# A change to a kernel

A Trainium2 kernel in raw Bass. Each change is traced through the code before it is run; then its result is given, and at the end why.

## The inputs

The reference program's inputs, by name, type and shape:

~~~text
L0_attn_x: float32 [4, 1024, 128]
L0_attn_W_in: float32 [256, 128]
L0_attn_W_state: float32 [128, 128]
L0_attn_W_dt: float32 [128, 128]
L0_attn_b_dt: float32 [128]
L0_attn_A_log: float32 [128]
L0_attn_W_C: float32 [128, 128]
L0_attn_D: float32 [128]
L0_attn_W_out: float32 [128, 128]
L0_ffn_gate_w: float32 [128, 8]
L0_ffn_gate_b: float32 [8]
L0_ffn_w1: float32 [8, 128, 512]
L0_ffn_b1: float32 [8, 512]
L0_ffn_w2: float32 [8, 512, 128]
L0_ffn_b2: float32 [8, 128]
L0_ffn_ln_g: float32 [128]
L0_ffn_ln_b: float32 [128]
L1_attn_xw: float32 [128]
L1_attn_rW: float32 [128, 128]
L1_attn_kW: float32 [128, 128]
L1_attn_vW: float32 [128, 128]
L1_attn_gW: float32 [128, 128]
L1_attn_r_la: float32 [64, 128]
L1_attn_r_lb: float32 [128, 64]
L1_attn_r_ll: float32 [128]
L1_attn_k_la: float32 [64, 128]
L1_attn_k_lb: float32 [128, 64]
L1_attn_k_ll: float32 [128]
L1_attn_v_la: float32 [64, 128]
L1_attn_v_lb: float32 [128, 64]
L1_attn_v_ll: float32 [128]
L1_attn_g_la: float32 [64, 128]
L1_attn_g_lb: float32 [128, 64]
L1_attn_g_ll: float32 [128]
L1_attn_d_la: float32 [64, 128]
L1_attn_d_lb: float32 [128, 64]
L1_attn_d_ll: float32 [128]
L1_attn_ln_w: float32 [8]
L1_attn_ln_b: float32 [8]
L1_attn_oW: float32 [128, 128]
L1_attn_init_state: float32 [16, 8, 8]
L1_attn_u: float32 [128]
L1_ffn_wg: float32 [8, 128]
L1_ffn_w1: float32 [8, 256, 128]
L1_ffn_w3: float32 [8, 256, 128]
L1_ffn_w2: float32 [8, 128, 256]
~~~

## The kernel

This version passes the check below. Parts that the changes do not touch are left out, as marked.

~~~python
from contextlib import ExitStack
import concourse.bass as bass
from concourse import mybir
F32 = mybir.dt.float32
F32R = mybir.dt.float32r
I32 = mybir.dt.int32
AX = mybir.AxisListType
ALU = mybir.AluOpType
ACT = mybir.ActivationFunctionType
P = 128
D = 128
NB, SEQ = 4, 1024
TOK = NB * SEQ
TILE = 512
SUB = TILE // P
NT = TOK // TILE
PAIRS = NT // 2
E = 8
FF = 512
FI = 256
WIDE = FF + FF // P
assert 2 * FI == FF
HEADS, HD = 16, 8
LORA = 64
EPS = 1e-5
TEMP = 0.9
DT_MAX = 10.0
RATE_EPS = 1e-4
BIG = 3.0e38
TOP = 2
GROUPS = TOK // P
PARTS_OF = {"gelu": (4, 12, 12, 4), "swiglu": (8, 12, 8, 4)}
PARTS = 4
EARLY = 2
MOST = max(max(groups) for groups in PARTS_OF.values())
BODY = 4
UNROLL = 2
def tiles_of(groups):
    tiles = [(g * P * TOP + E * (P - 1)) // P for g in groups]
    tiles[-1] += -sum(tiles) % BODY
    return tiles
PLACES = P * max(sum(tiles_of(groups)) for groups in PARTS_OF.values())
MOST_TILES = max(max(tiles_of(groups)) for groups in PARTS_OF.values())
VECTORS = ["L0_attn_b_dt", "L0_attn_A_log", "L0_attn_D", "L1_attn_xw", "L1_attn_r_ll", "L1_attn_k_ll",
           "L1_attn_v_ll", "L1_attn_g_ll", "L1_attn_d_ll", "L1_attn_u"]
COL = {n: i for i, n in enumerate(VECTORS)}
COL_WG = len(VECTORS)
COL_LNW = COL_WG + E
COL_LNB = COL_LNW + 1
COLS = COL_LNB + 1
SQUARES = ["Wu", "Wgate", "Wstate", "Wdt", "WC", "Wout", "rW", "kW", "vW", "gW", "oW"]
LORAS = "rkvgd"
SQ = {n: i for i, n in enumerate(SQUARES)}
LA = {"r": (0, 0), "k": (0, 1), "v": (1, 0), "g": (1, 1), "d": (2, 0)}
class Steps:
    def __init__(self, eng, sem, before, held=None):
        self.eng, self.sem, self.before, self.held, self.n = eng, sem, before, held, 0
    def step(self, ins):
        ins.then_inc(self.sem, 1)
        self.n += 1
    def settle(self):
        self.eng.wait_ge(self.sem, self.before + self.n)
    def settle_apart(self):
        self.settle()
        self.eng.sem_inc(self.held, 1)
class Layer:
    def __init__(self, nc, ctx, name):
        self.nc, self.ctx, self.name, self.sems = nc, ctx, name, []
        ctx.callback(self.clear)
    def sb(self, name, shape, dt=F32):
        return self.ctx.enter_context(self.nc.sbuf_tensor(f"{self.name}_{name}", shape, dt))
    def bank(self, name):
        return self.ctx.enter_context(self.nc.psum_tensor(f"{self.name}_{name}", [P, TILE], F32))
    def sem(self, name):
        self.sems.append(self.nc.alloc_semaphore(name=f"{self.name}_{name}"))
        return self.sems[-1]
    def clear(self):
        self.nc.clear_and_free_semaphores(self.sems)
        self.nc.all_engine_barrier()
def row(ap):
    return ap.rearrange("(a n) -> a n", a=1)
def of_tile(x, t):
    return x[:, bass.ds(t * SUB, SUB), :]
def of_group(x, t, s):
    return x[:, bass.ds(t * SUB + s, 1), :].rearrange("p a d -> p (a d)")
def clear(eng, res, slots_x, p, later):
    tiles = tiles_of(PARTS_OF["gelu"])
    start = sum(tiles[:p])
    n = tiles[p] if p < PARTS - 1 else PLACES // P - start
    eng.dma_start(slots_x[start * P:(start + n) * P, :].rearrange("(t p) d -> p t d", p=P),
                  res["zeros"][:, :, :].broadcast_to([P, n, D])).then_inc(later[f"slots_zeroed{p}"], 16)
def setup(nc, ins, x, res, ident, slots_x, later):
    with ExitStack() as ctx:
        L = Layer(nc, ctx, "setup")
        first_in = L.sem("first_in")
        small_in = L.sem("small_in")
        ready = L.sem("ready")
        block = ctx.enter_context(nc.Block())
        FIRST = PARTS_OF["gelu"][0]
        SMALL = 16 * 7
        @block.sync
        def _(sp):
            tokens = ins["L0_attn_x"].rearrange("b (g p) d -> p (b g) d", p=P)
            def small(dst, src):
                sp.dma_start(dst, src).then_inc(small_in, 16)
            sp.dma_start(x[:, 0:FIRST, :], tokens[:, 0:FIRST, :]).then_inc(first_in, 16)
            small(ident[:, :], ins["const_ident"])
            small(res["gate0"][:, :], ins["L0_ffn_gate_w"])
            small(res["gate_bias"][:, :], row(ins["L0_ffn_gate_b"]).broadcast_to([P, E]))
            small(res["before"][:, :], ins["const_before"])
            small(res["tile_start"][:, :], ins["const_tile_start"])
            small(res["post_g"][:, :], row(ins["L0_ffn_ln_g"]).broadcast_to([P, D]))
            small(res["post_b"][:, :], row(ins["L0_ffn_ln_b"]).broadcast_to([P, D]))
            sp.wait_ge(ready, 1)
            clear(sp, res, slots_x, 0, later)
            sp.dma_start(x[:, FIRST:, :], tokens[:, FIRST:, :]).then_inc(later["x_in"], 16)
            clear(sp, res, slots_x, 1, later)
            sp.dma_start(res["w1"][:, :, 0:FF], ins["L0_ffn_w1"].rearrange("e d f -> d e f")).then_inc(later["gelu_in"], 16)
            sp.dma_start(res["w1"][:, :, FF:WIDE], ins["b1_columns"]).then_inc(later["gelu_in"], 16)
            sp.dma_start(res["w2"][:, :, :], ins["L0_ffn_w2"].rearrange("e (c p) d -> p (e c) d", p=P)).then_inc(later["gelu_in"], 16)
            sp.dma_start(res["bias"][:, :], ins["L0_ffn_b2"].rearrange("(a e) f -> a (e f)", a=1).broadcast_to([P, E * D])).then_inc(later["bias_in"], 16)
            sp.wait_ge(first_in, 16)
        @block.gpsimd
        def _(pool):
            pool.memset(res["zeros"][:, :, :], 0.0)
            pool.memset(res["ones"][:, :], 1.0).then_inc(ready, 1)
            pool.memset(res["replace"][:, :, :], BIG)
            pool.memset(res["neg_half"][:, :], -0.5)
            pool.memset(res["e_temp"][:, :], float(2.718281828459045 ** (1.0 / TEMP)))
            pool.memset(res["eps"][:, :], EPS)
            pool.memset(res["e_one"][:, :], 2.718281828459045)
            pool.wait_ge(small_in, SMALL)
            for n in ("post_g", "post_b"):
                pool.tensor_scalar_mul(res[n][:, :], res[n][:, :], 0.5)
QUARTERS = 4
ATTENTION_LOADS = 1 + 1 + 9 + 2 * len(LORAS) + 1 + 2 + len(VECTORS) + 1
def attention_loads(ins, res, block_diag, later):
    raw_sq, raw_la, raw_lb = (res[n] for n in ("raw_sq", "raw_la", "raw_lb"))
    raw_cols = raw_la[LORA:LORA + COLS, 2, :]
    loads = []
    def load(dst, src, sem="attention_in"):
        loads.append(lambda eng: eng.dma_start(dst, src).then_inc(later[sem], 16))
    load(block_diag[:, :], ins["const_block"])
    load(raw_sq[:, 0:2, :], ins["L0_attn_W_in"].rearrange("(a p) d -> p a d", p=P))
    for k, n in enumerate(("L0_attn_W_state", "L0_attn_W_dt", "L0_attn_W_C", "L0_attn_W_out", "L1_attn_rW",
                           "L1_attn_kW", "L1_attn_vW", "L1_attn_gW", "L1_attn_oW")):
        load(raw_sq[:, 2 + k, :], ins[n])
    for q in LORAS:
        pair, half = LA[q]
        load(raw_la[half * LORA:(half + 1) * LORA, pair, :], ins[f"L1_attn_{q}_la"])
        load(raw_lb[:, pair, half * LORA:(half + 1) * LORA], ins[f"L1_attn_{q}_lb"])
    load(res["state0"][:, :], ins["L1_attn_init_state"].rearrange("h i j -> (h i) j"))
    for c, n in ((COL_LNW, "L1_attn_ln_w"), (COL_LNB, "L1_attn_ln_b")):
        load(raw_cols[c:c + 1, :].rearrange("a (h j) -> a h j", j=HD),
             ins[n].rearrange("(a b j) -> a b j", a=1, b=1).broadcast_to([1, HEADS, HD]))
    for n in VECTORS:
        load(raw_cols[COL[n]:COL[n] + 1, :], row(ins[n]))
    load(raw_cols[COL_WG:COL_WG + E, :], ins["L1_ffn_wg"])
    assert len(loads) == ATTENTION_LOADS
    for first in range(0, E, E // QUARTERS):
        es, rows = slice(first, first + E // QUARTERS), slice(first * FI // P, (first + E // QUARTERS) * FI // P)
        for n, w in (("raw_s1", "L1_ffn_w1"), ("raw_s3", "L1_ffn_w3")):
            load(res[n][:, rows, :], ins[w][es].rearrange("e (c p) h -> p (e c) h", p=P), "swiglu_in")
        load(res["raw_s2"][:, es, :], ins["L1_ffn_w2"][es].rearrange("e h i -> h e i"), "swiglu_in")
    return loads
def attention_weights(nc, L, res, ident, block_diag, attention_in):
    raw_sq, raw_la, raw_lb = (res[n] for n in ("raw_sq", "raw_la", "raw_lb"))
    row_of_j = L.sb("row_of_j", [P, HD])
    t1, t2, t3 = (L.sb(n, [P, 1]) for n in ("t1", "t2", "t3"))
    weight_turned = L.sem("weight_turned")
    weight_copied = L.sem("weight_copied")
    acted, summed = L.sem("acted"), L.sem("summed")
    split, misc = L.sem("split"), L.sem("misc")
    jobs = [(raw_la[0:LORA + COLS, 2, :], res["laT"][:, 2, 0:LORA + COLS], LORA + COLS, P)]
    jobs += [(raw_la[:, k, :], res["laT"][:, k, :], P, P) for k in range(2)]
    jobs += [(raw_lb[:, k, :], res["lbT"][:, k, :], P, P) for k in range(2)]
    jobs += [(raw_lb[:, 2, 0:LORA], res["lbT"][0:LORA, 2, :], P, LORA)]
    jobs += [(raw_sq[:, k, :], res["sqT"][:, k, :], P, P) for k in range(len(SQUARES))]
    a_log = res["cols"][:, COL["L0_attn_A_log"]:COL["L0_attn_A_log"] + 1]
    place = lambda banks, k: banks[k // 4][0:jobs[k][3], (k % 4) * P:(k % 4) * P + jobs[k][2]]
    def transposes(pe, banks):
        assert len(jobs) <= 4 * len(banks)
        pe.wait_ge(attention_in, 16 * ATTENTION_LOADS)
        for k, (src, _dst, rows, _cols) in enumerate(jobs):
            pe.transpose(place(banks, k), src, ident[0:rows, 0:rows]).then_inc(weight_turned, 1)
    def copies(act, banks):
        for k, (_src, dst, _rows, _cols) in enumerate(jobs):
            act.wait_ge(weight_turned, min((k // 4 + 1) * 4, len(jobs)))
            act.copy(dst, place(banks, k)).then_inc(weight_copied, 1)
    def rates(act):
        act.wait_ge(weight_copied, 1)
        act.activation(t1[:, :], a_log, ACT.Abs).then_inc(acted, 1)
        act.wait_ge(acted, 1)
        act.activation(t2[:, :], t1[:, :], ACT.Exp, scale=-1.0).then_inc(acted, 1)
        act.wait_ge(acted, 2)
        act.activation(t3[:, :], t2[:, :], ACT.Ln, bias=1.0).then_inc(acted, 1)
        act.wait_ge(summed, 2)
        act.activation(res["floor"][:, :], res["neg_rate"][:, :], ACT.Exp, scale=DT_MAX).then_inc(acted, 1)
    def spreads(dve):
        dve.wait_ge(attention_in, 16 * ATTENTION_LOADS)
        dve.tensor_reduce(row_of_j[:, :], ident[:, :].rearrange("p (h j) -> p j h", j=HD), AX.X, ALU.add).then_inc(split, 1)
        dve.wait_ge(split, 1)
        for j in range(HD):
            dve.tensor_scalar(res["spread"][:, j, :], block_diag[:, :], row_of_j[:, j:j + 1], None, ALU.mult)
    def negated(dve):
        dve.wait_ge(acted, 3)
        dve.scalar_tensor_tensor(t1[:, :], a_log, 0.0, t3[:, :], ALU.max, ALU.add).then_inc(summed, 1)
        dve.wait_ge(summed, 1)
        dve.tensor_scalar(res["neg_rate"][:, :], t1[:, :], RATE_EPS, -1.0, ALU.add, ALU.mult).then_inc(summed, 1)
    def head_matrices(pool):
        pool.wait_ge(attention_in, 16 * ATTENTION_LOADS)
        pool.memset(res["sel"][:, :, :], 0.0).then_inc(misc, 1)
        pool.wait_ge(misc, 1)
        for j in range(HD):
            pool.tensor_copy(res["sel"][:, j, :].rearrange("p (h j) -> p h j", j=HD)[:, :, j],
                             block_diag[:, :].rearrange("p (h j) -> p h j", j=HD)[:, :, j]).then_inc(misc, 1)
        pool.tensor_scalar_mul(res["head_mean"][:, :], block_diag[:, :], 1.0 / HD).then_inc(misc, 1)
        pool.wait_ge(misc, 2 + HD)
        pool.tensor_tensor(res["head_centre"][:, :], ident[:, :], res["head_mean"][:, :], ALU.subtract).then_inc(misc, 1)
    return {"transposes": transposes, "copies": copies, "rates": rates, "spreads": spreads, "negated": negated, "head_matrices": head_matrices}
def mixture(nc, name, kind, x, res, ident, slots_x, slots_y, spare, begun=None, prefetch=(), block_diag=None, out=None):
    gelu = kind == "gelu"
    PART_GROUPS, PART_TILES = PARTS_OF[kind], tiles_of(PARTS_OF[kind])
    GROUP0 = [sum(PART_GROUPS[:p]) for p in range(PARTS + 1)]
    TILE0 = [sum(PART_TILES[:p]) for p in range(PARTS + 1)]
    NTILES = TILE0[PARTS]
    F = FF if gelu else FI
    CH = F // P
    PREFETCH_FROM = 4
    XT = 3
    QUADS = [g // SUB for g in PART_GROUPS]
    QUAD0 = [g // SUB for g in GROUP0]
    SET = BODY // 2
    ITERS = NTILES // BODY
    LAG, RING = (1, 2) if gelu else (2, 4)
    BANKS = BODY
    DIGITS = UNROLL * BODY
    assert ITERS * BODY == NTILES and E ** DIGITS <= 2 ** 24 and 2 * SET == BODY and LAG <= SET and LAG + BODY <= DIGITS
    upto = lambda p: TILE0[p] // BODY
    ROUND = 1.5 * 2 ** 23
    gate_w = res["gate0"][:, :] if gelu else res["cols"][:, COL_WG:COL_WG + E]
    base = res["e_temp"] if gelu else res["e_one"]
    with ExitStack() as ctx:
        L = Layer(nc, ctx, name)
# ... lines 245 to 248 left out
        G = object()
# ... lines 250 to 255 left out
        pos, taken, free = (each(n, G, E) for n in ("pos", "taken", "free"))
        place = each("place", TOP, G)
        own = each("own", TOP, G)
        picked = each("picked", TOP, G, E)
        index = [L.sb(f"index{p}", [P, TOP, PART_GROUPS[p]], I32) for p in range(PARTS)]
        xT = L.sb("xT", [P, XT, TILE])
        ended = L.sb("ended", [1, MOST_TILES, E])
# ... lines 263 to 271 left out
        st2, mv2, ve2, rstd2 = each("st2", G, 6), each("mv2", G, 2), each("ve2", G), each("rstd2", G)
        small = L.sb("back_small", [P, TOP * PART_GROUPS[0], D])
        halves = lambda t, g: [t[:, k * g:(k + 1) * g, :] for k in range(TOP)]
        back = [halves(small, PART_GROUPS[0]), [t[:, 0:PART_GROUPS[1], :] for t in spare],
                halves(xn, PART_GROUPS[2]), halves(small, PART_GROUPS[3])]
# ... lines 277 to 283 left out
        CW = [g * E for g in PART_GROUPS]
# ... lines 285 to 290 left out
        index_ready, table_ready = L.sem("index_ready"), L.sem("table_ready")
        sent = [L.sem(f"sent{p}") for p in range(PARTS)]
        loaded = L.sem("loaded")
        weights_ready = [L.sem(f"weights_ready{j}") for j in range(BODY)]
# ... lines 295 to 300 left out
        stored = [L.sem(f"stored{k}") for k in range(2)]
        came = [[[L.sem(f"came{p}_{q}_{k}") for k in range(TOP)] for q in range(QUADS[p])] for p in range(PARTS)]
        gates_ready = L.sem("gates_ready")
        lower_scaled = L.sem("lower_scaled")
# ... lines 305 to 311 left out
        SENT = [16 * g * TOP for g in PART_GROUPS]
        group = lambda t, p: t[:, GROUP0[p]:GROUP0[p + 1]]
        def run(eng, body, beside, breaks=(), prepare=lambda i: None):
            i = 0
            while i < ITERS:
                n = i
                while n < ITERS - 1 and n > 0 and n not in beside and (n == i or n not in breaks):
                    n += 1
                if i in breaks:
# ... lines 321 to 332 left out
        def _(sp):
            w1 = res["w1" if gelu else "s13"]
            used = hid_ready if gelu else h_ready
            def load(i):
                sp.dma_start(xs[:, bass.ds((i & 1) * BODY, BODY), :],
                             slots_x[bass.ds(i * (BODY * P), BODY * P), :].rearrange("(j p) d -> p j d", p=P)).then_inc(loaded, 16)
            def experts_of(i):
                word = sp.value_load(words[0:1, bass.ds(i, 1)], min_val=0, max_val=E ** DIGITS - 1)
                return [sp.snap((word >> (3 * (LAG + j))) & (E - 1), min_val=0, max_val=E - 1) for j in range(BODY)]
            def fill(j, e):
                sp.dma_start(weights[:, j, :], w1[:, bass.ds(e, 1), :].rearrange("p a f -> p (a f)")).then_inc(weights_ready[j], 16)
            def body(i, needs=None, loads=True):
# ... lines 345 to 349 left out
                if needs:
                    sp.wait_ge(sent[needs], SENT[needs])
                    sp.wait_ge(table_ready, needs + 1)
                if loads:
# ... lines 354 to 356 left out
                    load(i + 2)
            sp.wait_ge(sent[0], SENT[0])
            load(0)
            if weights_in:
# ... lines 361 to 388 left out
        def _(pe):
            def turn_tokens(p, q):
                n = QUAD0[p] + q
                pe.wait_ge(xn_ready, n + 1)
                if p >= EARLY:
                    pe.wait_ge(xt_copied, n)
                if p > EARLY and q == 0:
                    pe.wait_ge(index_ready, p)
                for s in range(SUB):
                    last = pe.transpose(early[p][q][:, s * P:(s + 1) * P], xn[:, n * SUB + s, :], ident[:, :])
                last.then_inc(xt_ps, 1)
            def logits(p, q):
                n = QUAD0[p] + q
                pe.wait_ge(xt_copied, QUAD0[p + 1] if counts[p] is side else n + 1)
                for s in range(SUB):
                    g = q * SUB + s
                    last = pe.matmul(counts[p][:, g * E:(g + 1) * E], xT[:, n % XT, s * P:(s + 1) * P], gate_w, start=True, stop=True)
                last.then_inc(xt_used, 1)
            def count_tokens(p):
                pe.wait_ge(mask_ready, p + 1)
                chosen = mask[p][:, :, :].rearrange("p g e -> p (g e)")
                w = CW[p]
                pe.matmul(counts[p][:, w:2 * w], res["before"][:, :], chosen, start=True, stop=True)
                pe.matmul(counts[p][:, 2 * w:3 * w], res["ones"][:, :], chosen, start=True, stop=True).then_inc(counted, 1)
            def turn_set(k, half, i, odd):
                pe.wait_ge(loaded, i * 16 + 16)
                pe.wait_ge(set_ready, k + 1)
                for j in range(SET):
                    last = pe.transpose(turn[:, j * P:(j + 1) * P], xs[:, odd * BODY + half * SET + j, :], ident[:, :])
                last.then_inc(turned, 1)
            def first_products(s, j, i):
                if j % SET == 0:
                    pe.wait_ge(set_ready, i * 2 + (j // SET + 2))
                pe.wait_ge(weights_ready[j], i * 16 + 16)
                pe.wait_ge(hid_ready, s + 1)
                for c in range(FF // P):
                    last = pe.matmul(hb[j][:, c * P:(c + 1) * P], weights[:, j, c * P:(c + 1) * P], xsT[j // SET][:, j % SET, :],
                                     start=True, stop=True)
                last.then_inc(h_ready, 1)
            def second_products(s, j, e):
                pe.wait_ge(hid_ready, s + (1 + BANKS))
                pe.wait_ge(y_done, s + 1)
                r, o = j % RING, ob[j % 2]
                w2 = res["w2" if gelu else "s2"][:, :, :].rearrange("p (e c) d -> p e c d", e=E)
                for c in range(CH):
                    last = pe.matmul(o[:, 0:D], hid[:, r, c * P:(c + 1) * P], w2[:, bass.ds(e, 1), c, :].rearrange("p a d -> p (a d)"),
                                     start=c == 0, stop=c == CH - 1)
                last.then_inc(out_ready, 1)
            def word_of(i):
                return pe.value_load(words[0:1, bass.ds(i, 1)], min_val=0, max_val=E ** DIGITS - 1)
            def body(i, first, last, beside, ready):
                word, u, odd = ready
                expert_of = lambda d: pe.snap((word >> (3 * (u * BODY + d))) & (E - 1), min_val=0, max_val=E - 1)
                for j in range(BODY):
# ... lines 443 to 445 left out
                    first_products(s, j, i)
                    if first and j == LAG + 1:
                        pe.wait_ge(table_ready, 2)
                    if not (first and j < LAG):
                        second_products(s - LAG, j - LAG, expert_of(j))
                    if j == 2 and not last:
                        turn_set(i * 2 + 2, 0, i + 1, 1 - odd)
                    for part in beside.get(j, []):
# ... lines 454 to 489 left out
        def _(act):
            def copy_set(k, half):
                act.wait_ge(turned, k + 1)
                act.wait_ge(h_ready, k * SET + SET)
                act.copy(xsT[half][:, :, :], turn[:, 0:SET * P].rearrange("p (j d) -> p j d", j=SET)).then_inc(set_ready, 1)
            def nonlinear(s, j):
                act.wait_ge(h_ready, s + 1 + 2 * SET)
                if gelu:
                    act.wait_ge(out_ready, s + 1)
                    for c in range(CH):
                        last = act.activation(hid[:, j % RING, c * P:(c + 1) * P], hb[j][:, c * P:(c + 1) * P], ACT.Gelu,
                                              bias=weights[:, j, FF + c:FF + c + 1])
                    last.then_inc(hid_ready, 1)
                else:
                    act.activation(sil[:, j, :], hb[j][:, 0:FI], ACT.Silu).then_inc(sil_ready, 1)
            def store(k, odd):
                act.wait_ge(y_done, k * SET + SET + 2)
                act.dma_start(slots_y[bass.ds(k * (SET * P), SET * P), :].rearrange("(j p) d -> p j d", p=P), ys[odd][:, :, :])\
                   .then_inc(stored[odd], 16)
            def scale_lower(p, q):
                act.wait_ge(gates_ready, p + 1)
                act.wait_ge(came[p][q][0], 16 * SUB)
                for g in range(q * SUB, (q + 1) * SUB):
                    last = act.activation(back[p][0][:, g, :], back[p][0][:, g, :], ACT.Copy, scale=own[p][:, 0, g:g + 1])
                last.then_inc(lower_scaled, 1)
            def copy_tokens(p, q):
                n = QUAD0[p] + q
                act.wait_ge(xt_ps, n + 1)
                act.wait_ge(xt_used, n + 1)
                act.copy(xT[:, n % XT, :], early[p][q][:, :]).then_inc(xt_copied, 1)
            def body(i, first, last, beside, _ready):
                for j in range(BODY):
# ... lines 522 to 524 left out
                    nonlinear(s, j)
                    if j == 2 and not last:
                        copy_set(i * 2 + 2, 0)
                    if (j - LAG) % SET == 0:
                        k = (j - LAG) // SET - 1
                        if not (first and k < 0):
                            store(i * 2 + k, k % 2)
                    for part in beside.get(j, []):
# ... lines 533 to 562 left out
            for p, q in ((2, 1), (2, 2), (3, 0)) if gelu else ((2, 0), (2, 1), (3, 0)):
                if later_weights and p == 3:
                    later_weights["copies"](act, unused)
                scale_lower(p, q)
# ... lines 567 to 569 left out
        def _(dve):
            ch = Steps(dve, chain, 0, held)
            def stats(p):
                if p == 1 and tokens_in:
                    dve.wait_ge(tokens_in, 16)
                for g in range(GROUP0[p], GROUP0[p + 1]):
                    last = dve.bn_stats(st[:, g, :], x[:, g, :])
                ch.step(last)
                ch.settle()
                for g in range(GROUP0[p], GROUP0[p + 1]):
                    last = dve.bn_aggr(mv[:, g, :], st[:, g, :])
                ch.step(last)
                ch.settle()
                dve.tensor_scalar(group(ve, p), mv[:, GROUP0[p]:GROUP0[p + 1], 1], EPS, None, ALU.add).then_inc(var_ready, 1)
            def normalise(p):
                dve.wait_ge(rstd_ready, p + 1)
                for n in range(QUAD0[p], QUAD0[p + 1]):
                    for g in range(n * SUB, (n + 1) * SUB):
                        last = dve.tensor_scalar(xn[:, g, :], x[:, g, :], mv[:, g, 0:1], rstd[:, g:g + 1], ALU.subtract, ALU.mult)
                    last.then_inc(xn_ready, 1)
            def route(p):
# ... lines 591 to 602 left out
                dve.tensor_tensor(diff[p][:, :], top[p][:, :, 1], top[p][:, :, 0], ALU.subtract).then_inc(diff_ready, 1)
                ch.step(dve.tensor_copy(res["replace"][:, GROUP0[p]:GROUP0[p + 1], 0:TOP], top[p][:, :, 0:TOP]))
                ch.settle()
                for g in range(PART_GROUPS[p]):
# ... lines 607 to 611 left out
            def gates(p):
# ... lines 613 to 623 left out
                ch.settle()
                for k in range(TOP):
                    ch.step(dve.tensor_tensor(picked[p][:, k, :, :], pos[p][:, :, :],
                                              place[p][:, k, :].rearrange("p (g a) -> p g a", a=1).broadcast_to([P, PART_GROUPS[p], E]), ALU.is_equal))
                ch.settle()
                for k in range(TOP):
                    ch.step(dve.tensor_tensor(picked[p][:, k, :, :], picked[p][:, k, :, :], gate[p][:, :, :], ALU.mult))
                ch.settle()
# ... lines 632 to 680 left out
                so_far = digit(DIGITS - 1)
                for d in reversed(range(DIGITS - 1)):
                    to = packed[:, d % 2, lo:hi] if d else words[:, lo:hi]
                    ins = dve.scalar_tensor_tensor(to, so_far, float(E), digit(d), ALU.mult, ALU.add)
                    if d:
                        ch.step(ins)
                        ch.settle()
                    else:
                        ins.then_inc(table_ready, 1)
                    so_far = to
            def multiply(s, j):
                dve.wait_ge(sil_ready, s + 1)
                dve.wait_ge(out_ready, s + 1)
                dve.tensor_tensor(hid[:, j % RING, :], sil[:, j, :], hb[j][:, FI:2 * FI], ALU.mult).then_inc(hid_ready, 1)
            def output(s, j, kk, e):
                dve.wait_ge(out_ready, s + 1 + RING)
                if j % SET == 0:
                    dve.wait_ge(stored[j // SET], kk * 16 + 16)
                y, o = ys[j // SET][:, j % SET, :], ob[j % 2][:, 0:D]
                if gelu:
                    dve.tensor_tensor(y, o, res["bias"][:, bass.ds(e * D, D)], ALU.add).then_inc(y_done, 1)
                else:
                    dve.tensor_copy(y, o).then_inc(y_done, 1)
            def experts_of(i):
                if not gelu:
                    return [None] * DIGITS
                word = dve.value_load(words[0:1, bass.ds(i, 1)], min_val=0, max_val=E ** DIGITS - 1)
                return [dve.snap((word >> (3 * d)) & (E - 1), min_val=0, max_val=E - 1) for d in range(DIGITS)]
            def body(i, first, last, beside, ready):
                experts, u, _odd = ready
                for j in range(BODY):
                    s = i * BODY + j
                    if not gelu:
                        multiply(s, j)
                    if not (first and j < LAG):
                        output(s - LAG, (j - LAG) % BODY, i if j >= LAG else i - 1, experts[u * BODY + j])
                    for part in beside.get(j, []):
                        part()
                if last:
                    for d in range(LAG):
                        output(NTILES - LAG + d, BODY - LAG + d, ITERS - 1, experts[BODY + d])
            def await_table(p):
                dve.wait_ge(table_ready, p + 1)
                dve.sem_inc(held, 1)
            def combine(p, q):
                gs = range(q * SUB, (q + 1) * SUB)
                y = back[p]
                dve.wait_ge(came[p][q][1], 16 * SUB)
                dve.wait_ge(lower_scaled, QUAD0[p] + q + 1)
                for g in gs:
                    last = dve.scalar_tensor_tensor(y[0][:, g, :], y[1][:, g, :], own[p][:, 1, g:g + 1], y[0][:, g, :], ALU.mult, ALU.add)
                ch.step(last)
                ch.settle()
                wide = slice(q * SUB, (q + 1) * SUB)
                if not gelu:
                    xt = x[:, GROUP0[p] + q * SUB:GROUP0[p] + (q + 1) * SUB, :]
                    dve.scalar_tensor_tensor(xt, y[0][:, wide, :], 0.5, xt, ALU.mult, ALU.add).then_inc(combined, 1)
            def norm(p, q):
                if not gelu:
                    return
                gs = range(q * SUB, (q + 1) * SUB)
                wide = slice(q * SUB, (q + 1) * SUB)
                y = back[p]
                for g in gs:
                    last = dve.bn_stats(st2[p][:, g, :], y[0][:, g, :])
                ch.step(last)
                ch.settle()
                for g in gs:
                    last = dve.bn_aggr(mv2[p][:, g, :], st2[p][:, g, :])
                ch.step(last)
                ch.settle()
                dve.tensor_scalar(ve2[p][:, wide], mv2[p][:, wide, 1], EPS, None, ALU.add).then_inc(var2, 1)
                for g in gs:
                    last = dve.scalar_tensor_tensor(y[1][:, g, :], y[0][:, g, :], mv2[p][:, g, 0:1], res["post_g"][:, :], ALU.subtract, ALU.mult)
                ch.step(last)
            def finish(p, q):
                if not gelu:
                    return
                gs = range(q * SUB, (q + 1) * SUB)
                y = back[p]
                dve.wait_ge(rstd2_ready, QUAD0[p] + q + 1)
                ch.settle()
                if q == 0:
                    dve.wait_ge(shifted, p + 1)
                for g in gs:
                    xg = x[:, GROUP0[p] + g, :]
                    last = dve.scalar_tensor_tensor(xg, y[1][:, g, :], rstd2[p][:, g:g + 1], xg, ALU.mult, ALU.add)
                last.then_inc(combined, 1)
            dve.sem_inc(y_done, 2)
            for k in range(2):
                dve.sem_inc(stored[k], 16)
            if not gelu:
                dve.sem_inc(hid_ready, BANKS)
            dve.memset(expert[:, :], 0.0)
            stats(0)
            normalise(0)
            stats(1)
            route(0)
            places(0)
            normalise(1)
            table(0)
            stats(2)
            route(1)
            places(1)
            table(1)
            if gelu:
                normalise(2)
                stats(3)
            at = lambda f, *a: [lambda: f(*a)]
            beside = {2: {0: at(route, 2)},
                      3: {0: at(places, 2), 2: at(table, 2)},
                      5: {0: at(normalise, 3), 2: at(gates, 0)},
                      7: {0: at(route, 3)},
                      8: {0: at(places, 3), 2: at(table, 3)},
                      9: {0: at(gates, 1)},
                      11: {0: at(gates, 2)},
                      12: {2: at(combine, 0, 0), 3: at(norm, 0, 0)},
                      14: {0: at(gates, 3)},
                      16: {0: at(finish, 0, 0), 2: at(combine, 1, 0), 3: at(norm, 1, 0)},
                      17: {0: at(finish, 1, 0), 2: at(combine, 1, 1), 3: at(norm, 1, 1)},
                      18: {0: at(finish, 1, 1), 2: at(combine, 1, 2), 3: at(norm, 1, 2)},
                      19: {0: at(finish, 1, 2)},
                      22: {2: at(combine, 2, 0), 3: at(norm, 2, 0)}} if gelu else \
                     {1: {0: at(normalise, 2)},
                      3: {0: at(route, 2)},
                      4: {0: at(places, 2), 2: at(table, 2)},
                      5: {2: at(gates, 0)},
                      6: {0: at(stats, 3)},
                      7: {0: at(gates, 1)},
                      8: {0: at(normalise, 3)},
                      10: {0: at(route, 3)},
                      11: {0: at(places, 3), 2: at(table, 3)},
                      12: {0: at(gates, 2)},
                      13: {1: at(combine, 0, 0), 2: at(combine, 0, 1)},
                      15: {0: at(gates, 3)},
                      19: {0: at(combine, 1, 0), 2: at(combine, 1, 1)},
                      20: {0: at(combine, 1, 2)}}
            if gelu:
                dve.wait_ge(table_ready, 1)
                if bias_in:
                    dve.wait_ge(bias_in, 16)
                dve.sem_inc(held, 1)
            if later_weights:
                beside[20] = {1: at(later_weights["spreads"], dve)}
            run(dve, body, beside, {upto(p): (lambda p=p: await_table(p)) for p in range(1, PARTS)} if gelu else {}, experts_of)
            if gelu:
                combine(2, 1)
                norm(2, 1)
                combine(2, 2)
                norm(2, 2)
                finish(2, 0)
                combine(3, 0)
                norm(3, 0)
                finish(2, 1)
                finish(2, 2)
                if later_weights:
                    later_weights["negated"](dve)
                finish(3, 0)
            else:
                for p, q in ((2, 0), (2, 1), (3, 0)):
                    combine(p, q)
        @block.gpsimd
        def _(pool):
            def power(p):
                pool.wait_ge(var_ready, p + 1)
                pool.tensor_tensor(group(rstd, p), group(ve, p), res["neg_half"][:, 0:PART_GROUPS[p]], ALU.pow).then_inc(rstd_ready, 1)
            def gate_power(p):
                pool.wait_ge(diff_ready, p + 1)
                pool.tensor_tensor(e2[p][:, :], base[:, 0:PART_GROUPS[p]], diff[p][:, :], ALU.pow).then_inc(e2_ready, 1)
            def send(p):
                pool.wait_ge(index_ready, p + 1)
                if begun:
                    pool.wait_ge(begun[f"slots_zeroed{p}"], 16)
                for g in range(PART_GROUPS[p]):
                    for k in range(TOP):
                        pool.indirect_dma_start(slots_x[:, :], bass.IndirectOffsetOnAxis(index[p][:, k, g:g + 1], 0),
                                                xn[:, GROUP0[p] + g, :], None).then_inc(sent[p], 16)
            def shift(p):
                xt = x[:, GROUP0[p]:GROUP0[p + 1], :]
                pool.tensor_tensor(xt, xt, res["post_b"][:, :].rearrange("p (a d) -> p a d", a=1).broadcast_to([P, PART_GROUPS[p], D]), ALU.add)\
                    .then_inc(shifted, 1)
            def fetch(p, q):
                for k in range(TOP):
                    for g in range(q * SUB, (q + 1) * SUB):
                        pool.indirect_dma_start(back[p][k][:, g, :], None, slots_y[0:TILE0[p + 1] * P, :],
                                                bass.IndirectOffsetOnAxis(index[p][:, k, g:g + 1], 0)).then_inc(came[p][q][k], 16)
            def final_power(p, q):
                if gelu:
                    pool.wait_ge(var2, QUAD0[p] + q + 1)
                    wide = slice(q * SUB, (q + 1) * SUB)
                    pool.tensor_tensor(rstd2[p][:, wide], ve2[p][:, wide], res["neg_half"][:, wide], ALU.pow).then_inc(rstd2_ready, 1)
            def await_sets(sets):
                pool.wait_ge(stored[0], (sets + 1) // 2 * 16 + 16)
                pool.wait_ge(stored[1], sets // 2 * 16 + 16)
            power(0)
            power(1)
            send(0)
            power(2)
            send(1)
            gate_power(0)
            gate_power(1)
            if gelu:
                power(3)
            send(2)
            gate_power(2)
            if not gelu:
                power(3)
            await_sets(-(-TILE0[1] // SET))
            for q in range(QUADS[0]):
                fetch(0, q)
            send(3)
            gate_power(3)
            if gelu:
                for p in range(PARTS):
                    shift(p)
            await_sets(-(-TILE0[2] // SET))
            for q in range(QUADS[1]):
                fetch(1, q)
            for p in range(2):
                for q in range(QUADS[p]):
                    final_power(p, q)
            if later_weights:
                later_weights["head_matrices"](pool)
            for p in range(PARTS):
                pool.wait_ge(sent[p], SENT[p])
            await_sets(-(-TILE0[3] // SET))
            for q in range(QUADS[2]):
                fetch(2, q)
            final_power(2, 0)
            pool.wait_ge(combined, QUAD0[1])
            await_sets(NTILES // SET)
            fetch(3, 0)
            for q in range(1, QUADS[2]):
                final_power(2, q)
            final_power(3, 0)
def state_space(nc, x, res, ident, swiglu_in):
    STEPS_OF_TIME = SEQ // TILE
    PAIRS = [range(b, b + 2) for b in range(0, NB, 2)]
    col = lambda n: res["cols"][:, COL[n]:COL[n] + 1]
    w = lambda n: res["sqT"][:, SQ[n], :]
    with ExitStack() as ctx:
        L = Layer(nc, ctx, "ssm")
        per_batch = lambda n, shape=(P, TILE): [L.sb(f"{n}{b}", list(shape)) for b in range(NB)]
        xn = per_batch("xn", (P, SUB, D))
        xT, u, sg, ab, dt, nbt = (per_batch(n) for n in ("xT", "u", "sg", "ab", "dt", "nbt"))
        shift = per_batch("shift", (P, SUB))
        h = ab
        carry = per_batch("carry", (P, 1))
        per_step = lambda n, *shape: [per_batch(f"{n}{k}_", (P, *shape)) for k in range(STEPS_OF_TIME)]
        st, mv, ve, rstd = per_step("st", SUB, 6), per_step("mv", SUB, 2), per_step("ve", SUB), per_step("rstd", SUB)
        bank_a = [L.bank(f"bank_a{b}") for b in range(NB)]
        bank_b = [L.bank(f"bank_b{b}") for b in range(NB)]
        names = ("var_ready", "rstd_ready", "xn_ready", "xt_ps", "xt_ready", "ug_ready", "u_ready", "tanh_done", "sg_done",
                 "dt_ready", "bt_ready", "abs_done", "exp_done", "ln_done", "max_done", "dt_done", "decay_done",
                 "scan_done", "y_ready", "gated", "z_ready", "out_ready", "added", "chain")
        (var_ready, rstd_ready, xn_ready, xt_ps, xt_ready, ug_ready, u_ready, tanh_done, sg_done, dt_ready, bt_ready,
         abs_done, exp_done, ln_done, max_done, dt_done, decay_done, scan_done, y_ready, gated, z_ready, out_ready,
         added, chain) = (L.sem(n) for n in names)
        shift_ready = L.sem("shift_ready")
        weights_turned, weights_copied = L.sem("weights_turned"), L.sem("weights_copied")
        weights = []
        for half, raw in enumerate(("raw_s1", "raw_s3")):
            for k in range(0, E * FI // P, 4):
                e = slice(k * P // FI, (k + 4) * P // FI)
                weights.append(([res[raw][:, k + j, :] for j in range(4)], res["s13"][:, e, half * FI:(half + 1) * FI]))
        for k in range(0, E * FI // P, 4):
            weights.append(([res["raw_s2"][:, (k + j) // 2, ((k + j) % 2) * P:((k + j) % 2 + 1) * P] for j in range(4)],
                            res["s2"][:, k:k + 4, :]))
        banks = bank_a + bank_b
        block = ctx.enter_context(nc.Block())
        @block.tensor
        def _(pe):
            pe.wait_ge(swiglu_in, 16 * 3 * QUARTERS)
            for n, (srcs, _dst) in enumerate(weights):
                if n >= len(banks):
                    pe.wait_ge(weights_copied, n - len(banks) + 1)
                for j, src in enumerate(srcs):
                    last = pe.transpose(banks[n % len(banks)][:, j * P:(j + 1) * P], src, ident[:, :])
                last.then_inc(weights_turned, 1)
            pe.wait_ge(weights_copied, len(weights))
            with pe.Fori(0, STEPS_OF_TIME) as k:
                c = k * NB
                for b in range(NB):
                    pe.wait_ge(xn_ready, c + b + 1)
                    for s in range(SUB):
                        last = pe.transpose(bank_a[b][:, s * P:(s + 1) * P], xn[b][:, s, :], ident[:, :])
                    last.then_inc(xt_ps, 1)
                for b in range(NB):
                    pe.wait_ge(xt_ready, c + b + 1)
                    pe.matmul(bank_a[b][:, :], w("Wu"), xT[b][:, :], start=True, stop=True)
                    pe.wait_ge(added, c + b + 1)
                    pe.matmul(bank_b[b][:, :], w("Wgate"), xT[b][:, :], start=True, stop=True).then_inc(ug_ready, 1)
                for b in range(NB):
                    pe.wait_ge(u_ready, c + b + 1)
                    pe.matmul(bank_a[b][:, :], w("Wdt"), u[b][:, :], start=True, stop=True).then_inc(dt_ready, 1)
                for b in range(NB):
                    pe.wait_ge(sg_done, c + b + 1)
                    pe.matmul(bank_b[b][:, :], w("Wstate"), u[b][:, :], start=True, stop=True).then_inc(bt_ready, 1)
                for b in range(NB):
                    pe.wait_ge(scan_done, c + b + 1)
                    pe.matmul(bank_a[b][:, :], w("WC"), h[b][:, :], start=True, stop=True).then_inc(y_ready, 1)
                for b in range(NB):
                    pe.wait_ge(z_ready, c + b + 1)
                    for s in range(SUB):
                        last = pe.matmul(bank_b[b][:, s * P:(s + 1) * P], sg[b][:, s * P:(s + 1) * P], w("Wout"), start=True, stop=True)
                    last.then_inc(out_ready, 1)
        @block.scalar
        def _(act):
            for n, (_srcs, dst) in enumerate(weights):
                act.wait_ge(weights_turned, n + 1)
                act.copy(dst, banks[n % len(banks)][:, :].rearrange("p (c d) -> p c d", d=dst.shape[-1])).then_inc(weights_copied, 1)
            for k in range(STEPS_OF_TIME):
                c = k * NB
                for b in range(NB):
                    act.wait_ge(xt_ps, c + b + 1)
                    act.copy(xT[b][:, :], bank_a[b][:, :]).then_inc(xt_ready, 1)
                for b in range(NB):
                    act.wait_ge(ug_ready, c + b + 1)
                    act.copy(u[b][:, :], bank_a[b][:, :]).then_inc(u_ready, 1)
                    act.activation(sg[b][:, :], bank_b[b][:, :], ACT.Tanh, scale=0.5).then_inc(tanh_done, 1)
                for b in range(NB):
                    act.wait_ge(dt_ready, c + b + 1)
                    act.activation(ab[b][:, :], bank_a[b][:, :], ACT.Abs, bias=col("L0_attn_b_dt")).then_inc(abs_done, 1)
                for b in range(NB):
                    act.wait_ge(abs_done, c + b + 1)
                    act.activation(ab[b][:, :], ab[b][:, :], ACT.Exp, scale=-1.0).then_inc(exp_done, 1)
                for b in range(NB):
                    act.wait_ge(exp_done, c + b + 1)
                    act.activation(ab[b][:, :], ab[b][:, :], ACT.Ln, bias=1.0).then_inc(ln_done, 1)
                for b in range(NB):
                    act.wait_ge(dt_done, c + b + 1)
                    act.activation(dt[b][:, :], dt[b][:, :], ACT.Exp, scale=res["neg_rate"][:, 0:1]).then_inc(decay_done, 1)
                if k + 1 < STEPS_OF_TIME:
                    for b in range(NB):
                        act.wait_ge(shift_ready, c + b + 1)
                        act.wait_ge(xt_ps, c + b + 1)
                        for s in range(SUB):
                            last = act.activation(xn[b][:, s, :], of_group(x, k + 1 + b * STEPS_OF_TIME, s), ACT.Identity,
                                                  bias=shift[b][:, s:s + 1], scale=rstd[k + 1][b][:, s:s + 1])
                        last.then_inc(xn_ready, 1)
        @block.vector
        def _(dve):
            for b in range(NB):
                last = dve.memset(carry[b][:, :], 0.0)
            last.then_inc(chain, 1)
            dve.sem_inc(added, NB)
            ch = Steps(dve, chain, 1)
            def stats(k, batches):
                for b in batches:
                    for s in range(SUB):
                        last = dve.bn_stats(st[k][b][:, s, :], of_group(x, k + b * STEPS_OF_TIME, s))
                ch.step(last)
                ch.settle()
                for b in batches:
                    for s in range(SUB):
                        last = dve.bn_aggr(mv[k][b][:, s, :], st[k][b][:, s, :])
                ch.step(last)
                ch.settle()
                for b in batches:
                    dve.tensor_scalar(ve[k][b][:, :], mv[k][b][:, :, 1], EPS, None, ALU.add).then_inc(var_ready, 1)
            def normalise(b):
                dve.wait_ge(rstd_ready, b + 1)
                for s in range(SUB):
                    last = dve.tensor_scalar(xn[b][:, s, :], of_group(x, b * STEPS_OF_TIME, s), mv[0][b][:, s, 0:1],
                                             rstd[0][b][:, s:s + 1], ALU.subtract, ALU.mult)
                last.then_inc(xn_ready, 1)
# ... lines 1047 to 1097 left out
        def _(pool):
            for k in range(STEPS_OF_TIME):
                for b in range(NB):
                    pool.wait_ge(var_ready, k * NB + b + 1)
                    pool.tensor_tensor(rstd[k][b][:, :], ve[k][b][:, :], res["neg_half"][:, 0:SUB], ALU.pow).then_inc(rstd_ready, 1)
def receptance(nc, x, res, ident, block_diag):
    STEPS_OF_TIME = SEQ // TILE
    col = lambda n: res["cols"][:, COL[n]:COL[n] + 1]
    w = lambda n: res["sqT"][:, SQ[n], :]
    with ExitStack() as ctx:
        L = Layer(nc, ctx, "rwkv")
# ... lines 1109 to 1123 left out
        S = {}
# ... lines 1125 to 1131 left out
        NP = len(LORAS)
        mid = lambda b: xT[b][:, 1:TILE + 1]
        T = lambda b, k: tw[b][:, k, 0:TILE]
# ... lines 1135 to 1151 left out
                def expand(n, p):
                    pair, half = LA[p]
                    rows = slice(half * LORA, (half + 1) * LORA)
                    for b in range(NB):
                        if n == 0:
                            pe.wait_ge(S["tanh_d"], c + b + 1)
                        else:
                            pe.wait_ge(S["scaled"], k * (NP * NB) + (n - 1) * NB + b + 1)
                        pe.matmul(bank_a[b][:, :], res["lbT"][rows, pair, :], tw[b][rows, pair, 0:TILE], start=True, stop=True)\
                            .then_inc(S["lb_ready"], 1)
                def project(n, p):
                    for b in range(NB):
                        pe.wait_ge(S["xin_ready"], k * (NP * NB) + n * NB + b + 1)
                        if n == 0:
                            pe.wait_ge(S["tanh_vg"], c + b + 1)
                        else:
                            pe.wait_ge(S["copied"], k * (3 * NB) + (n - 1) * NB + b + 1)
                        pe.matmul(bank_b[b][:, :], w(p + "W"), q[p][b][:, :], start=True, stop=True).then_inc(S["proj_ready"], 1)
# ... lines 1170 to 1183 left out
                def values(j):
                    for b in range(NB):
                        if j == 0:
                            pe.wait_ge(S["bonus_done"], c + b + 1)
                            pe.wait_ge(S["vl_ready"], c + b + 1)
                        else:
                            pe.wait_ge(S["kv_done"], k * (HD * NB) + (j - 1) * NB + b + 1)
                        pe.matmul(bank_a[b][:, :], res["spread"][:, j, :], vh[b][:, :], start=True, stop=False)
                        pe.matmul(bank_a[b][:, :], res["spread"][:, j, :], vl[b][:, :], start=False, stop=True).then_inc(S["ve_ready"], 1)
                def head_sums(j):
                    for b in range(NB):
                        pe.wait_ge(S["m_done"], k * (HD * NB) + j * NB + b + 1)
                        pe.matmul(bank_b[b][:, :], res["sel"][:, j, :], T(b, 2), start=j == 0, stop=j == HD - 1).then_inc(S["sum_done"], 1)
# ... lines 1197 to 1213 left out
        def _(act):
# ... lines 1215 to 1218 left out
            with act.Fori(0, STEPS_OF_TIME) as k:
# ... lines 1220 to 1252 left out
                for j in range(HD):
                    n = k * (HD * NB) + j * NB
                    for b in range(NB):
                        if j == 0 and b == 0:
                            act.wait_ge(S["carried"], k * (HD * NB) + 1)
                        if j >= 2:
# ... lines 1259 to 1293 left out
            def normalise(k, b):
                dve.wait_ge(S["rstd_ready"], k * NB + b + 1)
                if k:
                    dve.wait_ge(S["xt_ps"], (k - 1) * NB + b + 1)
                for s in range(SUB):
                    last = dve.tensor_scalar(xn[b][:, s, :], of_group(x, k + b * STEPS_OF_TIME, s), mv[k][b][:, s, 0:1],
                                             rstd[k][b][:, s:s + 1], ALU.subtract, ALU.mult)
                last.then_inc(S["xn_ready"], 1)
# ... lines 1302 to 1315 left out
                def mix(n, p):
                    for b in range(NB):
                        dve.wait_ge(S["lb_ready"], k * (NP * NB) + n * NB + b + 1)
                        dve.scalar_tensor_tensor(q[p][b][:, :], bank_a[b][:, :], col(f"L1_attn_{p}_ll"), dx[b][:, :], ALU.add, ALU.mult)\
                            .then_inc(S["scaled"], 1)
# ... lines 1321 to 1395 left out
def build(nc, ins, out, layers=6):
    with ExitStack() as ctx:
        def sb(name, shape, dt=F32):
            return ctx.enter_context(nc.sbuf_tensor(name, shape, dt))
# ... lines 1400 to 1412 left out
        later = {n: nc.alloc_semaphore(name=n) for n in ("x_in", *(f"slots_zeroed{p}" for p in range(PARTS)), "gelu_in", "bias_in", "attention_in", "swiglu_in")}
        slots_x = nc.dram_tensor("slots_x", (PLACES, D), F32).ap()
        slots_y = nc.dram_tensor("slots_y", (PLACES, D), F32).ap()
        with ExitStack() as raw:
            for n, shape in (("raw_s1", [P, E * FI // P, D]), ("raw_s3", [P, E * FI // P, D]), ("raw_s2", [P, E, FI]),
                             ("s13", [P, E, FF]), ("s2", [P, E * FI // P, D])):
                res[n] = raw.enter_context(nc.sbuf_tensor(n, shape, F32))
            as_groups = lambda t: t.rearrange("p e f -> p (e f)").rearrange("p (g d) -> p g d", d=D)
            idle_first = [as_groups(res["s13"][:, k * E // 2:(k + 1) * E // 2, :]) for k in range(TOP)]
            idle = [res[n][:, :, :] for n in ("raw_s1", "raw_s3")]
            with ExitStack() as first:
                for n, shape in (("w1", [P, E, WIDE]), ("w2", [P, E * FF // P, D]), ("bias", [P, E * D]), ("raw_sq", [P, len(SQUARES), P]), ("raw_la", [P, 3, P]), ("raw_lb", [P, 3, P])):
                    res[n] = first.enter_context(nc.sbuf_tensor(n, shape, F32))
# ... lines 1426 to 1439 left out
_INS = ["L0_attn_x", "L0_attn_W_in", "L0_attn_W_state", "L0_attn_W_dt", "L0_attn_b_dt", "L0_attn_A_log", "L0_attn_W_C",
# ... lines 1441 to 1446 left out
def kernel(**inputs):
# ... lines 1448 to 1459 left out
    for n, a in given.items():
        arrays[f"in_{n}"] = a
        aps[n] = nc.dram_tensor(f"in_{n}", a.shape, _mybir.dt.from_np(a.dtype), kind="ExternalInput").ap()
    out = nc.dram_tensor("out_x", (NB, SEQ, D), F32, kind="ExternalOutput").ap()
# ... lines 1464 to 1467 left out
~~~

## The check

Each version is built for the chip and then run in the instruction-level simulator with its race detector on. The run must end, and the outputs must be finite and agree with the reference within bounds. A version can fail by a data race, a semaphore race, a deadlock, NaN or inf, wrong values, a read of memory that it has not written, or a refusal by the build. The simulator fills memory that was never written with NaN and refuses most reads of bytes that still belong to an earlier tile.

## Change 1, to the kernel above

~~~diff
--- before.py
+++ after.py
@@ -35,6 +35,7 @@
 MOST = max(max(groups) for groups in PARTS_OF.values())
 BODY = 4
 UNROLL = 2
+IN_FLIGHT = 2
 def tiles_of(groups):
     tiles = [(g * P * TOP + E * (P - 1)) // P for g in groups]
     tiles[-1] += -sum(tiles) % BODY
@@ -853,6 +854,9 @@
                     pool.wait_ge(begun[f"slots_zeroed{p}"], 16)
                 for g in range(PART_GROUPS[p]):
                     for k in range(TOP):
+                        n = g * TOP + k
+                        if n >= IN_FLIGHT:
+                            pool.wait_ge(sent[p], 16 * (n - IN_FLIGHT + 1))
                         pool.indirect_dma_start(slots_x[:, :], bass.IndirectOffsetOnAxis(index[p][:, k, g:g + 1], 0),
                                                 xn[:, GROUP0[p] + g, :], None).then_inc(sent[p], 16)
             def shift(p):
@@ -862,6 +866,11 @@
             def fetch(p, q):
                 for k in range(TOP):
                     for g in range(q * SUB, (q + 1) * SUB):
+                        n = k * SUB + g - q * SUB - IN_FLIGHT
+                        if n >= 0:
+                            pool.wait_ge(came[p][q][n // SUB], 16 * (n % SUB + 1))
+                        elif q:
+                            pool.wait_ge(came[p][q - 1][TOP - 1], 16 * (SUB + n + 1))
                         pool.indirect_dma_start(back[p][k][:, g, :], None, slots_y[0:TILE0[p + 1] * P, :],
                                                 bass.IndirectOffsetOnAxis(index[p][:, k, g:g + 1], 0)).then_inc(came[p][q][k], 16)
             def final_power(p, q):
~~~

### Trace

1. The diff, hunk by hunk.
 - Hunk 1 adds the constant `IN_FLIGHT = 2`. No memory is touched.
 - Hunk 2, in `send(p)` on gpsimd, adds `n = g * TOP + k` and, from n = 2, `pool.wait_ge(sent[p], 16 * (n - IN_FLIGHT + 1))` ahead of each scatter from `xn` to `slots_x`.
 - Hunk 3, in `fetch(p, q)` on gpsimd, adds waits on `came[p][q][n // SUB]` or `came[p][q - 1][TOP - 1]` ahead of each gather from `slots_y` to `back[p][k]`.

2. Send, the numbers. Part 0 has 4 groups in both kinds, so n runs 0 to 7 and `SENT[0] = 16 * 4 * 2 = 128`. Trips n = 0 and n = 1 issue at once. Trip n = 2 waits for 16, trip n = 3 for 32, n = 4 for 48, and n = 7 for 96. With 12 groups n runs to 23 and the last threshold is 16 * 22 = 352, below 384. Every threshold is reachable from scatters already issued: before trip n the issued total is 16n, and the threshold is 16(n - 1).

3. Can the send waits hang? The awaited increments come only from earlier scatters in the same function. These depend on `index_ready` and `slots_zeroed`, both awaited once before the loop. No other engine's progress is needed for them, so the pool only stalls longer. Later pool work such as `gate_power` is delayed, not put into a cycle, since the scatters complete by themselves. Deadlock is closed here.

4. Fetch, the numbers. With SUB = 4, for q = 0: at k = 0 local g = 0 and 1 give n = -2 and -1 with q false, so there is no wait. Local g = 2 gives n = 0: `came[p][0][0] >= 16`. Local g = 3 gives n = 1: 32. At k = 1, g = 0 gives n = 2: `came[..][0] >= 48`. Then n = 3: 64. Then n = 4 gives `came[..][1] >= 16`, and n = 5 gives 32. For q = 1 the first trip has n = -2: `came[p][0][1] >= 48`, and the second n = -1: 64. All indices fall within TOP and QUADS, and each threshold is covered by gathers already issued. No out-of-range index and no hang.

5. Which increments can meet `sent[0] >= 16` at n = 2? Scatters 0 and 1 are both issued with nothing between them, and both do `.then_inc(sent[p], 16)` on the same semaphore. The sum the pool waits for is 16, while 32 are outstanding. The Trainium skill's DMA page states that a DMA's 16 is made of +1 writes from engines that finish independently, and that with two DMAs in flight on one semaphore the wait for the earlier one can be passed by the later one's early completions. So eight from scatter 0 and eight from scatter 1, or other mixtures, can meet it.

6. Does sharing the gpsimd queue order the two? The same page says two DMAs through one engine or queue are not ordered in completion, and nothing orders DMAs across the 16 engines. So the order is not supplied. At n = 3 the wait for 32 is again ambiguous: scatter 2 has been issued, 48 are outstanding.

7. How did the former waits stand? `sp.wait_ge(sent[0], SENT[0])`, the pool's `sent[p], SENT[p]` and `came[p][q][1], 16 * SUB` all wait for the full total of their semaphore, which one set of increments alone can meet. `stored` is split in two by parity, with the reuse gated by `y_done`. The added waits are the first on `sent` and `came` below the total.

8. Same question in fetch: at n = 0 gathers 0 and 1 are outstanding on `came[p][0][0]`, and 16 is asked. At n = 3, asking 64 on `came[..][0]` is the full total and sound. The partial ones, 16, 32 and 48, share the fault.

9. Data effects: does any read depend on the partial waits? The scatters write `slots_x` from `xn`, and consumers still use full counts. Within a part, gathers write distinct `back` slices, read by `scale_lower` and `combine` after 64. Bytes and values remain right, with no new memory and no new operand, so data race, NaN and build refusal have no source here.

10. Weighing: the one fault is the partial wait on a semaphore with two DMAs in flight, first met in `send(0)` at n = 2, on every schedule since neither scatter is ordered before the wait. The forecast is a semaphore race. The remaining doubt is whether the detector treats same-queue gpsimd DMAs as completing in order.

Verdict before the run: it fails with a semaphore race (chance of passing: 8 in 100).

### Result

The version failed with a semaphore race.

~~~text
SemaphoreRace: Pool (I-7066) waits for semaphore $123 gelu0_sent0 >= 16, which can be met by Pool (I-7060) (incremented it to 16) and also by Pool (I-7063) (incremented it to 32): on hardware the wait may pass after either.
~~~

## Trying a fix

Step 5 found this fault: the wait `gelu0_sent0 >= 16` is the one at n = 2 in `send(0)`, and I-7060 and I-7063 are scatters 0 and 1, both outstanding. Steps 6 and 8 hold too. A repair must wait for the whole issued total: before each pair, `16 * n`, and likewise in `fetch`.

~~~diff
--- before.py
+++ after.py
@@ -856,6 +856,6 @@
                     for k in range(TOP):
                         n = g * TOP + k
-                        if n >= IN_FLIGHT:
-                            pool.wait_ge(sent[p], 16 * (n - IN_FLIGHT + 1))
+                        if n and n % IN_FLIGHT == 0:
+                            pool.wait_ge(sent[p], 16 * n)
                         pool.indirect_dma_start(slots_x[:, :], bass.IndirectOffsetOnAxis(index[p][:, k, g:g + 1], 0),
                                                 xn[:, GROUP0[p] + g, :], None).then_inc(sent[p], 16)
@@ -867,9 +867,9 @@
                 for k in range(TOP):
                     for g in range(q * SUB, (q + 1) * SUB):
-                        n = k * SUB + g - q * SUB - IN_FLIGHT
-                        if n >= 0:
-                            pool.wait_ge(came[p][q][n // SUB], 16 * (n % SUB + 1))
-                        elif q:
-                            pool.wait_ge(came[p][q - 1][TOP - 1], 16 * (SUB + n + 1))
+                        n = k * SUB + g - q * SUB
+                        if n and n % IN_FLIGHT == 0:
+                            pool.wait_ge(came[p][q][(n - 1) // SUB], 16 * ((n - 1) % SUB + 1))
+                        elif q and n == 0:
+                            pool.wait_ge(came[p][q - 1][TOP - 1], 16 * SUB)
                         pool.indirect_dma_start(back[p][k][:, g, :], None, slots_y[0:TILE0[p + 1] * P, :],
                                                 bass.IndirectOffsetOnAxis(index[p][:, k, g:g + 1], 0)).then_inc(came[p][q][k], 16)
~~~

Each added wait now asks for everything issued on its semaphore, and later increments are ordered after it. In `send` the thresholds are 32, 64, 96 and so on; in `fetch` 32 and 64 on `came[p][q][0]`, 32 on `came[p][q][1]`, and 64 across quads. At most two remain outstanding within a part. No semaphore or memory is added, and the waits need only earlier DMAs. The remaining doubt is a hidden fault in left-out lines. Chance of passing: 94 in 100.

The patched version passed the check.

The run confirms that the patch, with both hunks together, clears the race; neither hunk was run alone, and the patched version was not run on a chip. It cures the fault but gives up the sliding window: pairs of one part no longer overlap. The sentence "A repair must wait for the whole issued total" is too strong: one semaphore per slot in flight would also do. No added wait limits the pairs across parts.

## Why change 1 failed

The deciding rule comes from the Trainium skill's DMA page: a DMA's 16 is a sum of +1 writes from engines that finish independently, so a later DMA can fill an earlier one's count on a shared semaphore. Before the change, the printed waits on `sent` and `came` asked for `SENT` or `16 * SUB`, the full total.

On a chip the wait may pass early, but no bytes depend on it. The wait only throttles, and the consumers still wait for `SENT` or `16 * SUB`. The harm is a looser limit on DMAs in flight (not run).

The trace in hindsight. The forecast was right. Step 5 decided it, with step 6 ruling out the shared queue as an order.

Step 2 holds one false statement: "Part 0 has 4 groups in both kinds". `PARTS_OF` gives 4 for gelu and 8 for swiglu, so in swiglu n runs to 15, `SENT[0]` is 256 and the last threshold is 16 * 14 = 224. The verdict does not change, since the race is at n = 2.

The doubt in step 10, whether the detector treats same-queue Pool DMAs as ordered, is settled for these scatters: it does not. The same fault in `fetch` (step 8: 16, 32 and 48) was not reported. The patched version lacks it, because each wait there asks for everything issued so far on its semaphore: 32 after two gathers, 64 after four.

To carry over. When a change throttles DMAs that share one completion semaphore, check that every increment a wait does not count is ordered after the wait, or after the increments that it counts. A threshold equal to the full sum issued so far, with all later DMAs issued after the wait, is one way to meet this; one semaphore per slot in flight is another. A sliding window of two in flight on a single semaphore asks for less, and the later DMA can meet it.
